# A change to a kernel

A Trainium2 kernel in Tile for eight cores. Each change is traced through the code before it is run; then its result is given, and at the end why.

## The inputs

From the reference program:

~~~python
kernel_name = 'mk_seq_preln_d1_jaxref_r8_403096'
~~~

The reference program's inputs, by name, type and shape, before any split over the cores:

~~~text
L0_attn_inputs: bfloat16 [8, 1024, 128]
L0_attn_ln_gamma: bfloat16 [128]
L0_attn_ln_beta: bfloat16 [128]
L0_attn_Wq: bfloat16 [16, 16]
L0_attn_bq: bfloat16 [16]
L0_attn_Wk: bfloat16 [16, 16]
L0_attn_bk: bfloat16 [16]
L0_attn_Wv: bfloat16 [16, 16]
L0_attn_bv: bfloat16 [16]
L0_attn_Wp: bfloat16 [16, 16]
L0_attn_u_bias: bfloat16 [8, 16]
L0_attn_v_bias: bfloat16 [8, 16]
L0_attn_Wo: bfloat16 [128, 128]
L0_attn_bo: bfloat16 [128]
L0_ffn_Wr1: bfloat16 [128, 64]
L0_ffn_br1: bfloat16 [64]
L0_ffn_ln_scale: bfloat16 [64]
L0_ffn_ln_bias: bfloat16 [64]
L0_ffn_Wr2: bfloat16 [64, 8]
L0_ffn_br2: bfloat16 [8]
L0_ffn_W1: bfloat16 [8, 128, 1024]
L0_ffn_b1: bfloat16 [8, 1024]
L0_ffn_W2: bfloat16 [8, 512, 128]
L0_ffn_b2: bfloat16 [8, 128]
~~~

## The kernel

This version passes the check below.

~~~python
import math
import numpy as np
import concourse.bass as bass
import concourse.tile as tile
from concourse import mybir
BF = mybir.dt.bfloat16
F32 = mybir.dt.float32
AF = mybir.ActivationFunctionType
OP = mybir.AluOpType
AX = mybir.AxisListType
S, E, H, DH, NT = 1024, 128, 8, 16, 8
NEX, FF = 8, 512
ISC = 1.0 / math.sqrt(128.0)
NPRE = 0
BOUND2 = 64.0 * 75.0 * 75.0
def input_shard_spec():
    return {"L0_attn_inputs": (("core_a", "core_b", "hbm"), None, None)}
def _consts():
    import ml_dtypes
    bf = ml_dtypes.bfloat16
    p = np.arange(128)
    h, c = p // 16, p % 16
    ident = np.eye(128)
    bd = (h[:, None] == h[None, :]).astype(float)
    P0 = np.zeros((128, 2, 128))
    P1 = np.zeros((128, 2, 128))
    P2 = np.zeros((128, 2, 128))
    for i in range(128):
        g, hl = divmod(h[i], 4)
        P0[i, g, 32 * hl + c[i]] = 1
        P1[i, g, 32 * hl + 16 + c[i]] = 1
        if c[i] % 2 == 1:
            P2[i, g, 32 * hl + 16 + c[i] - 1] = -1
        else:
            P2[i, g, 32 * hl + 16 + c[i] + 1] = 1
    selE = np.zeros((128, 4))
    for r in range(128):
        if r % 32 < 16:
            selE[r, r // 32] = 1
    M = (p[:, None] > p[None, :]).astype(float)
    emask = np.ones((128, 64))
    emask[127, 56:64] = 0
    Mp = np.eye(128)
    Mp[0, :] = -1
    Mp[:, 0] = 0
    oneh = np.zeros((128, 1024))
    for e in range(8):
        oneh[e, 128 * e:128 * e + 128] = 1
    sel8 = np.zeros((128, 8))
    sel8[p, h] = 1
    small = np.concatenate(
        [ident, bd, P1.reshape(128, 256), P2.reshape(128, 256),
         -P2.reshape(128, 256), P0.reshape(128, 256), M, selE, emask, Mp, oneh, sel8], axis=1)
    offs = {}
    o = 0
    for n, w in [("ident", 128), ("bd", 128), ("P1", 256), ("P2", 256), ("P2n", 256), ("P0", 256),
                 ("M", 128), ("selE", 4), ("emask", 64), ("Mp", 128), ("oneh", 1024), ("sel8", 8)]:
        offs[n] = (o, w)
        o += w
    div = np.exp(np.arange(0, E, 2, dtype=np.float32) * np.float32(-math.log(10000.0) / E)).astype(np.float64)
    w = div[p // 2]
    n = np.arange(1026)
    C = np.cos(w[:, None] * n)
    Sn = np.sin(w[:, None] * n)
    PE = np.where((p % 2 == 0)[:, None], Sn, C)[:, :1024]
    trig = np.stack([C[:, 1023::-1], Sn[:, 1023::-1], C[:, 1:1025], Sn[:, 1:1025], PE])
    return small.astype(bf), offs, trig.astype(bf), ident.astype(np.float32)
def kernel(tc, ins, outs):
    nc = tc.nc
    out = outs[0][:, :, :]
    I = {k.replace("L0_attn_", "a_").replace("L0_ffn_", "f_"): v[(slice(None),) * len(v.shape)] for k, v in ins.items()}
    V, A, G, T, SY = nc.vector, nc.scalar, nc.gpsimd, nc.tensor, nc.sync
    small_np, offs, trig_np, id32_np = _consts()
    small_d = nc.inline_tensor(small_np, name="csmall")
    trig_d = nc.inline_tensor(trig_np, name="ctrig")
    id32_d = nc.inline_tensor(id32_np, name="cid32")
    from contextlib import ExitStack
    with ExitStack() as ctx:
        pool = ctx.enter_context(tc.sbuf_pool(name="pers", bufs=1))
        ps = ctx.enter_context(tc.psum_pool(name="ps", bufs=1))
        def sc(shape, dt=F32):
            return ps.tile(shape, dt, name="sc", tag="sc", bufs=3)
        def acc(shape, dt=F32):
            return ps.tile(shape, dt, name="acc", tag="acc", bufs=1)
        def cxt(shape, dt=F32):
            return ps.tile(shape, dt, name="cx", tag="cx", bufs=1)
        def t_(shape, dt, name):
            return pool.tile(shape, dt, name=name, tag=name)
        work = ctx.enter_context(tc.sbuf_pool(name="work", bufs=1))
        eps = t_([128, 4], F32, "eps")
        G.memset(eps[:, 0:1], 1e-10)
        G.memset(eps[:, 1:2], 1e-6)
        G.memset(eps[:, 2:3], 1e-5)
        G.memset(eps[:, 3:4], 1.0)
        junk = t_([128, 8], F32, "junk")
        A.activation(out=junk[:, 0:1], in_=eps[:, 3:4], func=AF.Sqrt)
        x_sb = t_([128, NT, E], BF, "x_sb")
        xv = I["a_inputs"][0].rearrange("(h p t) e -> h p t e", h=2, p=128)
        for hf in range(2):
            SY.dma_start(out=x_sb[:, 4 * hf:4 * hf + 4], in_=xv[hf])
        cs = t_([128, small_np.shape[1]], BF, "cs")
        wrep = t_([128, 4, 16], BF, "wrep")
        A.dma_start(out=cs[:, 0:256], in_=small_d[:, 0:256])
        for i, k in enumerate(["Wq", "Wk", "Wv", "Wp"]):
            A.dma_start(out=wrep[:, i, :], in_=I["a_" + k].unsqueeze(0).broadcast_to([8, 16, 16]))
        cols = t_([128, 6], BF, "cols")
        for i, k in enumerate(["ln_gamma", "ln_beta"]):
            SY.dma_start(out=cols[:, i:i + 1], in_=I["a_" + k].unsqueeze(1))
        for i, k in enumerate(["u_bias", "v_bias"]):
            SY.dma_start(out=cols[:, 2 + i:3 + i], in_=I["a_" + k].rearrange("h d -> (h d)").unsqueeze(1))
        for i, k in enumerate(["bq", "bk"]):
            G.dma_start(out=cols[:, 4 + i:5 + i], in_=I["a_" + k].unsqueeze(1).unsqueeze(0).broadcast_to([8, 16, 1]))
        trigs = [work.tile([128, 1024], BF, name="trig%d" % i, tag="gg", bufs=4) for i in range(4)] + [t_([128, 1024], BF, "trig4")]
        SY.dma_start(out=trigs[4][:], in_=trig_d[4])
        SY.dma_start(out=cs[:, 256:], in_=small_d[:, 256:])
        for i in range(4):
            SY.dma_start(out=trigs[i][:], in_=trig_d[i])
        def con(n):
            o, w = offs[n]
            return cs[:, o:o + w]
        bvb = t_([128, 16], BF, "bvb")
        SY.dma_start(out=bvb[:], in_=I["a_bv"].partition_broadcast(128))
        bob = t_([128, 128], BF, "bob")
        SY.dma_start(out=bob[:], in_=I["a_bo"].partition_broadcast(128))
        wo = t_([128, 128], BF, "wo")
        SY.dma_start(out=wo[:], in_=I["a_Wo"][:, :])
        id32 = t_([128, 128], F32, "id32")
        SY.dma_start(out=id32[:], in_=id32_d[:, :])
        rb = t_([128, 3, 64], BF, "rb")
        for i, k in enumerate(["br1", "ln_scale", "ln_bias"]):
            SY.dma_start(out=rb[:, i, :], in_=I["f_" + k].partition_broadcast(128))
        br2b = t_([128, 8], BF, "br2b")
        SY.dma_start(out=br2b[:], in_=I["f_br2"].partition_broadcast(128))
        wr1 = t_([128, 64], BF, "wr1")
        SY.dma_start(out=wr1[:], in_=I["f_Wr1"][:, :])
        wr2b = t_([128, 8], BF, "wr2b")
        for i in range(2):
            SY.dma_start(out=wr2b[64 * i:64 * i + 64, :], in_=I["f_Wr2"][:, :])
        b2s = t_([8, 128], BF, "b2s")
        SY.dma_start(out=b2s[:], in_=I["f_b2"][:, :])
        big = pool.tile([128, 16384], BF, name="w1r", tag="big", bufs=1)
        w1 = big[:, 0:8192].rearrange("p (e f) -> p e f", e=NEX)
        SY.dma_start(out=w1, in_=I["f_W1"].rearrange("e d f -> d e f"))
        w1c = big[:, 8192:16384].rearrange("p (e f) -> p e f", e=NEX)
        SY.dma_start(out=w1c, in_=I["f_W1"][:, 0, :].partition_broadcast(128))
        w2 = t_([128, NEX, 4, 128], BF, "w2")
        SY.dma_start(out=w2[:], in_=I["f_W2"].rearrange("e (c f) d -> f e c d", f=128))
        ident = con("ident")
        bd3 = con("bd").rearrange("p (h d) -> p h d", h=8)
        wbd = t_([128, 4, 8, 16], BF, "wbd")
        wpad = t_([128, 2, 8, 32], BF, "wpad")
        G.memset(wpad[:], 0.0)
        def wexp(dst, i):
            G.tensor_tensor(out=dst, in0=bd3, in1=wrep[:, i, :].unsqueeze(1).broadcast_to([128, 8, 16]), op=OP.mult)
        wexp(wbd[:, 0], 0)
        wexp(wpad[:, 1, :, 0:16], 1)
        wexp(wbd[:, 3], 3)
        wexp(wpad[:, 0, :, 0:16], 0)
        wexp(wbd[:, 2], 2)
        def ln_stats(src, t0, t1, st, mv):
            for t in range(t0, t1):
                V.bn_stats(out=st[:, t, :], in_=src[:, t, :])
            for t in range(t0, t1):
                V.bn_aggr(out=mv[:, t, :], in_=st[:, t, :])
        st0 = t_([128, NT, 6], F32, "st0")
        mv0 = t_([128, NT, 2], F32, "mv0")
        r0 = t_([128, NT], F32, "r0")
        zq = work.tile([128, 2048], BF, name="zq", tag="gT", bufs=3)
        z = zq[:, 0:1024].rearrange("p (t e) -> p t e", t=NT)
        xnT = t_([128, 1032], BF, "xnT")
        colf = t_([128, 8], F32, "colf")
        colb = t_([128, 2], BF, "colb")
        G.memset(xnT[:, 1024:1032], 0.0)
        for hf in range(2):
            ts = slice(4 * hf, 4 * hf + 4)
            ln_stats(x_sb, 4 * hf, 4 * hf + 4, st0, mv0)
            A.activation(out=r0[:, ts], in_=mv0[:, ts, 1], func=AF.Sqrt, scale=1.0 + 1e-5, bias=eps[:, 0:1])
            V.reciprocal(out=r0[:, ts], in_=r0[:, ts])
            for t in range(4 * hf, 4 * hf + 4):
                V.tensor_scalar(out=z[:, t], in0=x_sb[:, t], scalar1=mv0[:, t, 0:1], scalar2=r0[:, t:t + 1], op0=OP.subtract, op1=OP.mult)
            if hf == 0:
                V.tensor_copy(out=colf[:, 0:6], in_=cols[:])
                V.tensor_tensor(out=colf[:, 6:7], in0=colf[:, 4:5], in1=colf[:, 3:4], op=OP.add)
                V.tensor_tensor(out=colb[:, 0:1], in0=colf[:, 4:5], in1=colf[:, 2:3], op=OP.add)
                V.tensor_copy(out=colb[:, 1:2], in_=colf[:, 5:6])
            zp = sc([128, 4, 128], BF)
            for t in range(4):
                T.transpose(zp[:, t], z[:, 4 * hf + t], ident)
            A.activation(out=xnT[:, 512 * hf:512 * hf + 512].rearrange("e (p t) -> e t p", t=4), in_=zp[:], func=AF.Identity,
                         scale=colf[:, 0:1], bias=colf[:, 1:2])
        A.activation(out=junk[:, 1:2], in_=r0[:, 7:8], func=AF.Exp)
        wpT_ps = sc([128, 128], BF)
        T.transpose(wpT_ps[:], wbd[:, 3].rearrange("p h d -> p (h d)"), ident)
        wpT = t_([128, 128], BF, "wpT")
        V.tensor_copy(out=wpT[:], in_=wpT_ps[:])
        qh = zq[:, 1024:2048]
        a = t_([128, 1032], BF, "a")
        G.memset(a[:, 1024:1032], 0.0)
        tCA = work.tile([128, 1032], BF, name="tCA", tag="pt", bufs=8)
        tSA = work.tile([128, 1032], BF, name="tSA", tag="pt", bufs=8)
        tCB = work.tile([128, 1032], BF, name="tCB", tag="pt", bufs=8)
        tSB = work.tile([128, 1032], BF, name="tSB", tag="pt", bufs=8)
        G.memset(tCB[:, 1024:1032], 0.0)
        G.memset(tSB[:, 1024:1032], 0.0)
        QA = t_([128, 2, 1024], BF, "QA")
        QB = t_([128, 2, 1024], BF, "QB")
        K = t_([128, 2, 1032], BF, "K")
        G.memset(K[:, :, 1024:1032], 0.0)
        pbias = t_([128, 2, 2], F32, "pbias")
        def P(n, g):
            return con(n)[:, 128 * g:128 * g + 128]
        def wg(i, g):
            return wpad[:, i, 4 * g:4 * g + 4].rearrange("p h d -> p (h d)")
        H2 = [slice(0, 512), slice(512, 1024)]
        for sl in H2:
            qp = sc([128, 512])
            T.matmul(qp[:], lhsT=wbd[:, 0].rearrange("p h d -> p (h d)"), rhs=xnT[:, sl], start=True, stop=True)
            A.activation(out=qh[:, sl], in_=qp[:], func=AF.Identity, bias=colf[:, 6:7])
            ap_ = sc([128, 512])
            T.matmul(ap_[:], lhsT=wpT[:], rhs=qh[:, sl], start=True, stop=True)
            A.activation(out=a[:, sl], in_=ap_[:], func=AF.Copy)
            V.tensor_tensor(out=tCA[:, sl], in0=a[:, sl], in1=trigs[0][:, sl], op=OP.mult)
            V.tensor_tensor(out=tSA[:, sl], in0=a[:, sl], in1=trigs[1][:, sl], op=OP.mult)
        pb_ps = sc([128, 2, 2])
        for g in range(2):
            T.matmul(pb_ps[:, g, :], lhsT=P("P0", g), rhs=colb[:], start=(g == 0), stop=True, skip_group_check=True)
        V.tensor_copy(out=pbias[:], in_=pb_ps[:])
        for sl in H2:
            V.tensor_tensor(out=tSB[:, sl], in0=a[:, sl], in1=trigs[3][:, sl], op=OP.mult)
            V.tensor_tensor(out=tCB[:, sl], in0=a[:, sl], in1=trigs[2][:, sl], op=OP.mult)
        def projK(g, hf, eng=None):
            sl = H2[hf]
            kp = (sc if eng is not None else acc)([128, 512])
            T.matmul(kp[:], lhsT=wg(1, g), rhs=xnT[:, sl], start=True, stop=False)
            T.matmul(kp[:], lhsT=P("P1", g), rhs=trigs[4][:, sl], start=False, stop=True)
            if eng is not A:
                V.tensor_scalar(out=K[:, g, sl], in0=kp[:], scalar1=pbias[:, g, 1:2], scalar2=None, op0=OP.add)
            else:
                A.activation(out=K[:, g, sl], in_=kp[:], func=AF.Identity, bias=pbias[:, g, 1:2])
        def projQ(g, A_, hf, eng=None):
            sl = H2[hf]
            qp = (sc if eng is not None else acc)([128, 512])
            rs = sl if A_ else slice(512 * hf + 1, 512 * hf + 513)
            T.matmul(qp[:], lhsT=wg(0, g), rhs=xnT[:, sl], start=True, stop=False)
            T.matmul(qp[:], lhsT=P("P1", g), rhs=(tCA if A_ else tCB)[:, rs], start=False, stop=False)
            T.matmul(qp[:], lhsT=P("P2" if A_ else "P2n", g), rhs=(tSA if A_ else tSB)[:, rs], start=False, stop=True)
            dst = (QA if A_ else QB)[:, g, sl]
            if eng is None:
                V.tensor_scalar(out=dst, in0=qp[:], scalar1=pbias[:, g, 0:1], scalar2=None, op0=OP.add)
            else:
                A.activation(out=dst, in_=qp[:], func=AF.Identity, bias=pbias[:, g, 0:1])
        for hf in range(2):
            projK(0, hf, V)
        for hf in range(2):
            projQ(0, False, hf, A)
        for hf in range(2):
            projQ(0, True, hf, A)
        Vt = t_([128, NT, 8, 32], BF, "Vt")
        Vs = t_([128, NT, 8, 16], BF, "Vs")
        G.memset(Vt[:], 0.0)
        G.memset(Vt[:, :, :, 16:17], 1.0)
        wv = wbd[:, 2].rearrange("p h d -> p (h d)")
        bv4 = bvb[:].unsqueeze(1).broadcast_to([128, 32, 16])
        def projV(s, hfs=(0, 1), al=None):
            for hf in hfs:
                vp = (al or acc)([128, 4, 128])
                for t in range(4):
                    if s == 0:
                        cl = xnT[:, 512 * hf + 128 * t:512 * hf + 128 * t + 128]
                    else:
                        cl = xnT[:, 512 * hf + t + 1:512 * hf + t + 510:4]
                    T.matmul(vp[:, t], lhsT=cl, rhs=wv, start=(t == 0), stop=True, skip_group_check=True)
                dst = Vt[:, 4 * hf:4 * hf + 4, :, 0:16] if s == 0 else Vs[:, 4 * hf:4 * hf + 4]
                V.tensor_tensor(out=dst.rearrange("p t h d -> p (t h) d"), in0=vp[:].rearrange("p t (h d) -> p (t h) d", h=8), in1=bv4, op=OP.add)
        projV(0, al=sc)
        prod = t_([128, 2, 1024], BF, "prod")
        Es = t_([128, NT, 8], F32, "Es")
        xbo = t_([128, NT, 128], F32, "xbo")
        x2 = t_([128, NT, 128], F32, "x2")
        Mi = t_([128, 128], mybir.dt.int16, "Mi")
        V.tensor_copy(out=Mi[:], in_=con("M"))
        Mb = Mi[:].unsqueeze(1).broadcast_to([128, 8, 128])
        sdp = {}
        G.tensor_tensor(out=xbo[:], in0=x_sb[:], in1=bob[:].unsqueeze(1).broadcast_to([128, NT, 128]), op=OP.add)
        def sd_prod(g):
            V.tensor_tensor(out=prod[:, g], in0=QA[:, g], in1=K[:, g, 1:1025], op=OP.mult)
        def sd_mm():
            ep = acc([128, NT, 8])
            sdp[0] = ep
            for t in range(NT):
                o = 512 * (t // 4) + t % 4
                for g in range(2):
                    T.matmul(ep[:, t, 4 * g:4 * g + 4], lhsT=prod[:, g, o:o + 509:4], rhs=con("selE"), start=(t == 0 and g == 0), stop=True, skip_group_check=True)
            A.activation(out=Es[:], in_=ep[:], func=AF.Exp, scale=ISC)
        def sd_mask():
            V.tensor_tensor(out=Es[:], in0=Es[:], in1=con("emask").rearrange("p (t h) -> p t h", t=NT), op=OP.mult)
        sqt = {}
        sqs = {}
        nrm = t_([128, 4], F32, "nrm")
        nr1 = t_([1, 4], F32, "nr1")
        flag = t_([1, 1], mybir.dt.int32, "flag")
        def bound_sq(i):
            src = [a[:, 0:1024], QA[:, 0], QA[:, 1], K[:, 0, 0:1024], K[:, 1, 0:1024]][i]
            if i // 2 not in sqt:
                sqt[i // 2] = work.tile([128, 2048], BF, name="sq", tag="gT", bufs=3)
            sqs[i] = sqt[i // 2][:, 1024 * (i % 2):1024 * (i % 2) + 1024]
            V.tensor_tensor(out=sqs[i], in0=src, in1=src, op=OP.mult)
        bps = {}
        def bound_mm():
            bp = acc([128, 3, 8, 8])
            for t in range(NT):
                for i in range(5):
                    o = ((i + 1) // 2, 4 * ((i + 1) % 2)) if i else (0, 0)
                    w = 4 if i else 8
                    T.matmul(bp[:, o[0], t, o[1]:o[1] + w], lhsT=sqs[i][:, 128 * t:128 * t + 128], rhs=con("selE") if i else con("sel8"),
                             start=(t == 0 and i == 0), stop=True, skip_group_check=True)
            V.tensor_reduce(out=nrm[:, 0:3], in_=bp[:].rearrange("p i t h -> p i (t h)"), op=OP.max, axis=AX.X)
        def bound_fin():
            np_ = acc([1, 3, 128])
            for i in range(3):
                T.transpose(np_[:, i], nrm[:, i:i + 1], id32[:])
            V.tensor_reduce(out=nr1[:, 0:3], in_=np_[:], op=OP.max, axis=AX.X)
            V.tensor_tensor(out=nr1[:, 1:2], in0=nr1[:, 1:2], in1=nr1[:, 2:3], op=OP.mult)
            V.scalar_tensor_tensor(out=nr1[:, 3:4], in0=nr1[:, 0:1], scalar=8.0, in1=nr1[:, 1:2], op0=OP.mult, op1=OP.add)
            V.tensor_scalar(out=flag[:], in0=nr1[:, 3:4], scalar1=BOUND2, scalar2=None, op0=OP.is_le)
        w1p = t_([128, NEX, 2 * FF], BF, "w1p")
        def prep_w1(e, j):
            sl_ = slice(512 * j, 512 * j + 512)
            G.tensor_tensor(out=w1p[:, e, sl_], in0=w1[:, e, sl_], in1=w1c[:, e, sl_], op=OP.subtract)
            if j == 1:
                SY.dma_start(out=w1p[0:1, e], in_=I["f_b1"][e:e + 1, :])
        def segs_of(qf, kt):
            d = kt - 4 * qf
            if 0 <= d < 4:
                sg = []
                if d > 0:
                    sg.append((QB, 0, 0, 128 * d))
                if d < 3:
                    sg.append((QA, 128 * d, 128 * (d + 1), 512 - 128 * (d + 1)))
                return sg, 384
            return [(QA if d < 0 else QB, 0, 0, 512)], 512
        pts = {}
        def score_mm(qf, g, kt, prs):
            q0 = 512 * qf
            segs, n = segs_of(qf, kt)
            sps = {pr: sc([128, 2, 512]) for pr in prs}
            for si, (Qx, po, qo, w) in enumerate(segs):
                for pr in prs:
                    for j in range(2):
                        rr = slice(64 * pr + 32 * j, 64 * pr + 32 * j + 32)
                        T.matmul(sps[pr][:, j, po:po + w], lhsT=K[rr, g, 128 * kt:128 * kt + 128], rhs=Qx[rr, g, q0 + qo:q0 + qo + w],
                                 start=(si == 0), stop=True, skip_group_check=True)
            return sps
        def score_exp(qf, g, kt, pr, sp):
            n = segs_of(qf, kt)[1]
            pt_ = work.tile([128, 1032], BF, name="pt", tag="pt", bufs=8)
            pt = pt_[:, 0:1024].rearrange("p (j q) -> p j q", j=2)
            A.activation(out=pt[:, :, 0:n], in_=sp[:, :, 0:n], func=AF.Exp, scale=ISC)
            qc = 128 * kt - 1 - 512 * qf
            if 0 <= qc < 512:
                G.memset(pt[0:1, :, qc:qc + 1], 0.0)
            pts[qf, g, kt, 2 * pr] = pt[:, 0]
            pts[qf, g, kt, 2 * pr + 1] = pt[:, 1]
        def diag_mm(qf, g, pr):
            q0 = 512 * qf
            sb_ = sc([128, 2, 512])
            sa_ = sc([128, 2, 512])
            for tl, Qx in ((sb_, QB), (sa_, QA)):
                for t in range(4):
                    for j in range(2):
                        rr = slice(64 * pr + 32 * j, 64 * pr + 32 * j + 32)
                        tt = slice(q0 + 128 * t, q0 + 128 * t + 128)
                        T.matmul(tl[:, j, 128 * t:128 * t + 128], lhsT=K[rr, g, tt], rhs=Qx[rr, g, tt], start=(t == 0), stop=True, skip_group_check=True)
            V.copy_predicated(out=sa_[:].rearrange("p j (t q) -> p (j t) q", t=4), mask=Mb, data=sb_[:].rearrange("p j (t q) -> p (j t) q", t=4))
            return sa_
        def diag_exp(qf, g, pr, sa_):
            pt = work.tile([128, 8, 128], BF, name="ptd", tag="ptd", bufs=4)
            A.activation(out=pt[:].rearrange("p a q -> p (a q)"), in_=sa_[:].rearrange("p j q -> p (j q)"), func=AF.Exp, scale=ISC)
            G.affine_select(out=pt[:], in_=pt[:], pattern=[[0, 8], [-1, 128]], compare_op=OP.not_equal, fill=0.0, base=-1, channel_multiplier=1)
            for j in range(2):
                pts[qf, g, "d", 2 * pr + j] = pt[:, 4 * j:4 * j + 4].rearrange("p t q -> p (t q)")
        cxs = {}
        cTs = {}
        def pv(qf, g, u, first, last):
            if first:
                cxs[qf, g] = cxt([128, 512])
            cx = cxs[qf, g]
            if u == "d":
                sgl = [(4 * qf + t, 128 * t, 128 * t, 128) for t in range(4)]
            else:
                sgl = [(u, po, qo, w) for (_, po, qo, w) in segs_of(qf, u)[0]]
            for si, (kt, po, qo, w) in enumerate(sgl):
                for hl in range(4):
                    T.matmul(cx[32 * hl:32 * hl + 32, qo:qo + w], lhsT=Vt[:, kt, 4 * g + hl, :], rhs=pts[qf, g, u, hl][:, po:po + w],
                             start=(first and si == 0), stop=last, skip_group_check=True)
            if last:
                if g == 0:
                    cTs[qf] = work.tile([128, 2, 512], BF, name="cT", tag="cT", bufs=2)
                V.tensor_copy(out=cTs[qf][:, g], in_=cx[:])
        cnT = [t_([128, 4, 128], BF, "cnT%d" % i) for i in range(2)]
        def post_a(qf):
            for _ in post_ag(qf):
                pass
        def post_ag(qf):
            cT = cTs[qf]
            ts = slice(4 * qf, 4 * qf + 4)
            ev = work.tile([128, 4, 8, 16], F32, name="ev", tag="ev", bufs=2)
            G.tensor_tensor(out=ev[:].rearrange("p t h d -> p (t h) d"), in0=Vs[:, ts].rearrange("p t h d -> p (t h) d"),
                            in1=Es[:, ts].rearrange("p t h -> p (t h)").unsqueeze(2).broadcast_to([128, 32, 16]), op=OP.mult)
            ctp = acc([128, 4, 8, 32], BF)
            for t in range(4):
                for g in range(2):
                    T.transpose(ctp[:, t, 4 * g:4 * g + 4].rearrange("p h d -> p (h d)"), cT[:, g, t:t + 509:4], ident)
            den = work.tile([128, 4, 8], F32, name="den", tag="den", bufs=2)
            V.tensor_tensor(out=den[:], in0=ctp[:, :, :, 16], in1=Es[:, ts], op=OP.add)
            V.reciprocal(out=den[:], in_=den[:])
            yield
            V.tensor_tensor(out=ev[:].rearrange("p t h d -> p (t h) d"), in0=ctp[:, :, :, 0:16].rearrange("p t h d -> p (t h) d"),
                            in1=ev[:].rearrange("p t h d -> p (t h) d"), op=OP.add)
            cn = work.tile([128, 4, 128], BF, name="cn", tag="cn", bufs=2)
            V.tensor_tensor(out=cn[:].rearrange("p t (h d) -> p (t h) d", h=8), in0=ev[:].rearrange("p t h d -> p (t h) d"),
                            in1=den[:].rearrange("p t h -> p (t h)").unsqueeze(2).broadcast_to([128, 32, 16]), op=OP.mult)
            yield
            cnp = acc([128, 4, 128], BF)
            for t in range(4):
                T.transpose(cnp[:, t], cn[:, t], ident)
            V.tensor_copy(out=cnT[qf][:], in_=cnp[:])
        mhalf = t_([128, 64], F32, "mhalf")
        G.memset(mhalf[:], -0.5)
        wr1f = t_([128, 64], F32, "wr1f")
        V.tensor_copy(out=wr1f[:], in_=wr1[:])
        wr2 = t_([128, 2, 8], F32, "wr2")
        G.memset(wr2[:], 0.0)
        for i in range(2):
            V.tensor_scalar(out=wr2[64 * i:64 * i + 64, i], in0=wr2b[64 * i:64 * i + 64, :], scalar1=0.5, scalar2=None, op0=OP.mult)
        zT1 = [t_([128, 512], BF, "zT1_%d" % i) for i in range(2)]
        wTs = [t_([8, 512], BF, "wTs_%d" % i) for i in range(2)]
        R = {}
        def rt(n, shape, dt=F32):
            return work.tile(shape, dt, name=n, tag=n, bufs=1)
        def rsqrt4(dst, src, e):
            V.tensor_scalar(out=dst, in0=src, scalar1=e, scalar2=None, op0=OP.add)
            G.tensor_tensor(out=dst, in0=dst, in1=mhalf[:, 0:4], op=OP.pow)
        def post_b(hf):
            ts = slice(4 * hf, 4 * hf + 4)
            op_ = acc([128, 4, 128])
            for t in range(4):
                T.matmul(op_[:, t], lhsT=cnT[hf][:, t], rhs=wo[:], start=(t == 0), stop=True, skip_group_check=True)
            V.tensor_tensor(out=x2[:, ts], in0=op_[:], in1=xbo[:, ts], op=OP.add)
        def rbb(i):
            return rb[:, i, :].unsqueeze(1).broadcast_to([128, 4, 64])
        def router(hf):
            for _ in router_g(hf):
                pass
        def router_g(hf):
            st2, mv2, r2 = rt("st2", [128, 4, 6]), rt("mv2", [128, 4, 2]), rt("r2", [128, 4])
            z2 = rt("z2", [128, 4, 128])
            xh = x2[:, 4 * hf:4 * hf + 4]
            ln_stats(xh, 0, 4, st2, mv2)
            rsqrt4(r2[:], mv2[:, :, 1], 1e-5)
            yield
            for t in range(4):
                V.tensor_scalar(out=z2[:, t], in0=xh[:, t], scalar1=mv2[:, t, 0:1], scalar2=r2[:, t:t + 1], op0=OP.subtract, op1=OP.mult)
            yield
            zp = acc([128, 4, 128])
            for t in range(4):
                T.transpose(zp[:, t], z2[:, t], id32[:])
            zf = rt("zf", [128, 4, 128])
            V.tensor_copy(out=zf[:], in_=zp[:])
            V.tensor_copy(out=zT1[hf][:], in_=zf[:].rearrange("p a b -> p (a b)"))
            G.memset(zT1[hf][0:1, :], 1.0)
            yield
            hp = acc([128, 4, 64])
            for t in range(4):
                T.matmul(hp[:, t], lhsT=zf[:, t], rhs=wr1f[:], start=(t == 0), stop=True, skip_group_check=True)
            hs = rt("hs", [128, 4, 64])
            V.tensor_tensor(out=hs[:], in0=hp[:], in1=rbb(0), op=OP.add)
            st3, mv3, r3 = rt("st3", [128, 4, 6]), rt("mv3", [128, 4, 2]), rt("r3", [128, 4])
            ln_stats(hs, 0, 4, st3, mv3)
            rsqrt4(r3[:], mv3[:, :, 1], 1e-6)
            yield
            for t in range(4):
                V.tensor_scalar(out=hs[:, t], in0=hs[:, t], scalar1=mv3[:, t, 0:1], scalar2=r3[:, t:t + 1], op0=OP.subtract, op1=OP.mult)
            V.tensor_tensor(out=hs[:], in0=hs[:], in1=rbb(1), op=OP.mult)
            V.tensor_tensor(out=hs[:], in0=hs[:], in1=rbb(2), op=OP.add)
            h3 = rt("h3", [128, 4, 64])
            V.tensor_tensor(out=h3[:], in0=hs[:], in1=hs[:], op=OP.mult)
            V.tensor_scalar(out=h3[:], in0=h3[:], scalar1=0.7978845608028654 * 0.044715, scalar2=0.7978845608028654, op0=OP.mult, op1=OP.add)
            V.tensor_tensor(out=h3[:], in0=h3[:], in1=hs[:], op=OP.mult)
            yield
            A.activation(out=h3[:], in_=h3[:], func=AF.Tanh)
            yield
            V.scalar_tensor_tensor(out=hs[:], in0=h3[:], scalar=1.0, in1=hs[:], op0=OP.add, op1=OP.mult)
            yield
            gp = acc([128, 2, 128])
            for t in range(2):
                T.transpose(gp[:, t], hs[:, 2 * t:2 * t + 2].rearrange("p a b -> p (a b)"), id32[:])
            gTr = rt("gTr", [128, 2, 128])
            V.tensor_copy(out=gTr[:], in_=gp[:])
            yield
            lp = acc([128, 4, 8])
            for t in range(2):
                T.matmul(lp[:, 2 * t:2 * t + 2], lhsT=gTr[:, t], rhs=wr2[:], start=(t == 0), stop=True, skip_group_check=True)
            lg, top = rt("lg", [128, 4, 8]), rt("top", [128, 4, 8])
            V.tensor_tensor(out=lg[:], in0=lp[:], in1=br2b[:].unsqueeze(1).broadcast_to([128, 4, 8]), op=OP.add)
            for t in range(4):
                V.max(out=top[:, t], in_=lg[:, t])
            dm = rt("dm", [128, 4, 2])
            V.tensor_tensor(out=dm[:, :, 0], in0=top[:, :, 0], in1=top[:, :, 1], op=OP.subtract)
            yield
            A.activation(out=dm[:, :, 0], in_=dm[:, :, 0], func=AF.Tanh, scale=0.5)
            yield
            V.tensor_scalar(out=dm[:, :, 1], in0=dm[:, :, 0], scalar1=-0.5, scalar2=0.5, op0=OP.mult, op1=OP.add)
            V.tensor_scalar(out=dm[:, :, 0], in0=dm[:, :, 0], scalar1=0.5, scalar2=0.5, op0=OP.mult, op1=OP.add)
            m1, m2 = rt("m1", [128, 4, 8]), rt("m2", [128, 4, 8])
            for m, k in ((m1, 0), (m2, 1)):
                V.tensor_tensor(out=m[:], in0=lg[:], in1=top[:, :, k:k + 1].broadcast_to([128, 4, 8]), op=OP.is_equal)
                V.tensor_tensor(out=m[:], in0=m[:], in1=dm[:, :, k:k + 1].broadcast_to([128, 4, 8]), op=OP.mult)
            V.tensor_tensor(out=m1[:], in0=m1[:], in1=m2[:], op=OP.add)
            yield
            wp_ = acc([8, 4, 128])
            for t in range(4):
                T.transpose(wp_[:, t], m1[:, t], id32[:])
            V.tensor_copy(out=wTs[hf][:], in_=wp_[:].rearrange("p a b -> p (a b)"))
        ze = {}
        def gate(hf, e):
            bp = acc([128, 512])
            T.matmul(bp[:], lhsT=con("oneh")[0:8, 128 * e:128 * e + 128], rhs=wTs[hf][:], start=True, stop=True)
            z = work.tile([128, 512], BF, name="ze", tag="ze", bufs=3)
            V.tensor_tensor(out=z[:], in0=bp[:], in1=zT1[hf][:], op=OP.mult)
            ze[hf, e] = z
        hxt = pool.tile([128, 16384], BF, name="hx", tag="big", bufs=1)
        hx = hxt[:, 0:4096 * max(NPRE, 1)].rearrange("p (e j c q) -> p e j c q", e=max(NPRE, 1), j=2, c=4)
        def pre(e, j, c):
            if j == 0 and (0, e) not in ze:
                gate(0, e)
            xp = acc([128, 512])
            T.matmul(xp[:], lhsT=w1p[:, e, 512 * j + 128 * c:512 * j + 128 * c + 128], rhs=(zT1[0] if j else ze[0, e])[:], start=True, stop=True)
            V.tensor_copy(out=hx[:, e, j, c], in_=xp[:])
        def keep_busy(w=512):
            dp = acc([128, 512])
            T.matmul(dp[:, 0:w], lhsT=ident, rhs=cs[:, 0:w], start=True, stop=True)
        ys = {}
        def second(hf, e, gT, cs_):
            yp = ys[hf]
            for t in range(4):
                for c in cs_:
                    T.matmul(yp[:, t], lhsT=gT[:, c, 128 * t:128 * t + 128], rhs=w2[:, e, c], start=False, stop=(e == NEX - 1 and c == 3), skip_group_check=True)
        def begin(hf):
            ys[hf] = cxt([128, 4, 128])
            for t in range(4):
                T.matmul(ys[hf][:, t], lhsT=wTs[hf][:, 128 * t:128 * t + 128], rhs=b2s[:], start=(t == 0), stop=False, skip_group_check=True)
        def gtile():
            return work.tile([128, 2048], BF, name="gT", tag="gT", bufs=3)[:].rearrange("p (c q) -> p c q", c=4)
        def expert_pre(e):
            gT = gtile()
            for cc in range(2):
                gg = work.tile([128, 1024], BF, name="gg", tag="gg", bufs=4)[:].rearrange("p (c q) -> p c q", c=2)
                A.activation(out=gg, in_=hx[:, e, 1, 2 * cc:2 * cc + 2], func=AF.Gelu_apprx_tanh)
                V.tensor_tensor(out=gT[:, 2 * cc:2 * cc + 2], in0=gg, in1=hx[:, e, 0, 2 * cc:2 * cc + 2], op=OP.mult)
            second(0, e, gT, range(4))
        def expert(hf, e):
            if (hf, e) not in ze:
                gate(hf, e)
            gT = gtile()
            for cc in range(2):
                xg = sc([128, 2, 512])
                for j in range(2):
                    c = 2 * cc + j
                    T.matmul(xg[:, j], lhsT=w1p[:, e, 512 + 128 * c:640 + 128 * c], rhs=zT1[hf][:], start=True, stop=True)
                gg = work.tile([128, 1024], BF, name="gg", tag="gg", bufs=4)[:].rearrange("p (c q) -> p c q", c=2)
                A.activation(out=gg, in_=xg[:], func=AF.Gelu_apprx_tanh)
                xl = sc([128, 2, 512])
                for j in range(2):
                    c = 2 * cc + j
                    T.matmul(xl[:, j], lhsT=w1p[:, e, 128 * c:128 * c + 128], rhs=ze[hf, e][:], start=True, stop=True)
                V.tensor_tensor(out=gT[:, 2 * cc:2 * cc + 2], in0=xl[:], in1=gg, op=OP.mult)
            return gT
        mine = t_([128, NT * 128], BF, "mine")
        every = [t_([128, 8, 512], BF, "every")] * 2
        def finish(hf):
            sl = slice(512 * hf, 512 * hf + 512)
            V.tensor_tensor(out=mine[:, sl].rearrange("p (t e) -> p t e", t=4), in0=ys[hf][:], in1=x2[:, 4 * hf:4 * hf + 4], op=OP.add)
            with tc.collective(replica_groups=[list(range(8))], shared_outs=[every[hf][:]], sems=1) as cc:
                (recv,) = cc.sems
                cc.remote_dma_broadcast_einops(every[hf][:], mine[:, sl], remote_sem=recv, repeat="R p f -> S p R f")
                cc.wait_inc(recv, 16, acquire=[every[hf][:]])
            SY.dma_start(out=out.rearrange("r (h p t) e -> h p r (t e)", h=2, p=128)[hf], in_=every[hf][:])
        units = []
        for qf in range(2):
            for g in range(2):
                kts = [4, 5, 6, 7, 0, 1, 2, 3] if qf == 0 else [0, 1, 2, 3, 4, 5, 6, 7]
                for i, kt in enumerate(kts):
                    units.append((qf, g, kt, i))
        with tc.manual_schedule():
            half0 = []
            for f, args in [(projK, ()), (projQ, (False,)), (projQ, (True,))]:
                for hf in range(2):
                    half0.append((f, (1,) + args + (hf,)))
            w1l = [(prep_w1, (i // 2, i % 2)) for i in range(16)]
            half0 = dict(enumerate(half0))
            half0.update({6: (projV, (1, (0,))), 7: (projV, (1, (1,))), 9: (sd_mm, ()), 12: (bound_mm, ()), 14: (bound_fin, ())})
            dve0 = {0: (bound_sq, (0,)), 1: (bound_sq, (1,)), 2: (sd_prod, (0,)), 3: (bound_sq, (3,)),
                    7: (sd_prod, (1,)), 8: (bound_sq, (2,)), 9: (bound_sq, (4,)), 10: (sd_mask, ())}
            pre_l = [(e, 1, c) for e in range(NPRE) for c in range(4)] + [(e, 0, c) for e in range(NPRE) for c in range(4)]
            def stage0():
                yield from post_ag(0)
                yield
                post_b(0)
                yield from router_g(0)
            chain = None
            zready = wready = False
            steps = 0
            pend = []
            dlast = None
            for n, (qf, g, kt, i) in enumerate(units):
                if dlast is None:
                    sps = score_mm(qf, g, kt, (0, 1))
                    for pr in range(2):
                        score_exp(qf, g, kt, pr, sps[pr])
                else:
                    sp0 = score_mm(qf, g, kt, (0,))[0]
                    score_exp(qf, g, kt, 0, sp0)
                    diag_exp(*dlast)
                    dlast = None
                    sp1 = score_mm(qf, g, kt, (1,))[1]
                    score_exp(qf, g, kt, 1, sp1)
                while len(pend) > 1:
                    pv(*pend.pop(0))
                pend.append((qf, g, kt, i == 0, False))
                if i == 7:
                    pend.insert(len(pend) - 1, (qf, g, "d", False, False))
                    pend[-1] = (qf, g, kt, False, True)
                if n == 17:
                    chain = stage0()
                if chain is not None and next(chain, "end") == "end":
                    chain = None
                    wready = True
                if 4 <= n and w1l:
                    f, args = w1l.pop(0)
                    f(*args)
                for d in (half0, dve0):
                    if n in d:
                        f, args = d.pop(n)
                        f(*args)
                if n >= 23:
                    for _ in range(-(-len(pre_l) // (32 - n))):
                        if pre_l and (pre_l[0][1] == 1 or wready):
                            pre(*pre_l.pop(0))
                if i in (1, 4):
                    dlast = (qf, g, i // 3, diag_mm(qf, g, i // 3))
            while pend:
                pv(*pend.pop(0))
            for a_ in pre_l:
                pre(*a_)
            if chain is not None:
                for _ in chain:
                    pass
            assert not half0
        post_a(1)
        rv = nc.values_load(flag[0:1, 0:1], min_val=0, max_val=1)
        with tc.If(rv < 1):
            MM = hxt[:, 0:2048].bitcast(mybir.dt.int16)
            DD = hxt[:, 2048:4096].bitcast(mybir.dt.int16)
            G.memset(MM, 1)
            G.memset(DD, 0)
            G.affine_select(out=MM, in_=MM, pattern=[[1, 2048]], compare_op=OP.is_gt, fill=0, base=-1024, channel_multiplier=-1)
            G.affine_select(out=DD, in_=DD, pattern=[[1, 2048]], compare_op=OP.not_equal, fill=1, base=-1025, channel_multiplier=-1)
            cnn = hxt[:, 4096:5120].rearrange("p (t e) -> p t e", t=NT)
            for qt in range(NT):
                qs = slice(128 * qt, 128 * qt + 128)
                ms = slice(1024 - 128 * qt, 2048 - 128 * qt)
                cc8 = work.tile([128, 8], F32, name="cc8", tag="cc8", bufs=2)
                cp = acc([128, 8])
                for g in range(2):
                    T.matmul(cp[:, 4 * g:4 * g + 4], lhsT=prod[:, g, qs], rhs=con("selE"), start=(g == 0), stop=True, skip_group_check=True)
                V.tensor_copy(out=cc8[:], in_=cp[:])
                for h in range(H):
                    g, hl = divmod(h, 4)
                    rr = slice(32 * hl, 32 * hl + 32)
                    sA, sB = sc([128, 1024]), sc([128, 1024])
                    for tl, Qx in ((sA, QA), (sB, QB)):
                        for sl in H2:
                            T.matmul(tl[:, sl], lhsT=Qx[rr, g, qs], rhs=K[rr, g, sl], start=True, stop=True)
                    sS = work.tile([128, 2048], BF, name="sS", tag="gT", bufs=3)[:].bitcast(F32)
                    V.tensor_copy(out=sS, in_=sA[:])
                    V.copy_predicated(out=sS, mask=MM[:, ms], data=sB[:])
                    V.copy_predicated(out=sS, mask=DD[:, ms], data=cc8[:, h:h + 1].broadcast_to([128, 1024]))
                    mx = work.tile([128, 2], F32, name="mx", tag="mx", bufs=2)
                    V.tensor_reduce(out=mx[:, 0:1], in_=sS, op=OP.max, axis=AX.X)
                    V.tensor_scalar(out=mx[:, 0:1], in0=mx[:, 0:1], scalar1=-ISC, scalar2=None, op0=OP.mult)
                    pb = hxt[:, 5120:6144]
                    A.activation(out=pb, in_=sS, func=AF.Exp, scale=ISC, bias=mx[:, 0:1], accum_out=mx[:, 1:2])
                    V.reciprocal(out=mx[:, 1:2], in_=mx[:, 1:2])
                    pp = acc([128, 8, 128], BF)
                    for kt in range(8):
                        T.transpose(pp[:, kt], pb[:, 128 * kt:128 * kt + 128], ident)
                    pT = hxt[:, 6144:7168].rearrange("p (k q) -> p k q", k=8)
                    V.tensor_copy(out=pT, in_=pp[:])
                    co = acc([128, 16])
                    for kt in range(8):
                        T.matmul(co[:], lhsT=pT[:, kt], rhs=Vt[:, kt, h, 0:16], start=(kt == 0), stop=(kt == 7))
                    V.tensor_scalar(out=cnn[:, qt, 16 * h:16 * h + 16], in0=co[:], scalar1=mx[:, 1:2], scalar2=None, op0=OP.mult)
            for hf in range(2):
                cp2 = acc([128, 512], BF)
                for t in range(4):
                    T.transpose(cp2[:, 128 * t:128 * t + 128], cnn[:, 4 * hf + t], ident)
                V.tensor_copy(out=cnT[hf][:], in_=cp2[:].rearrange("e (p t) -> e t p", t=4))
            post_b(0)
            router(0)
            for e in range(NPRE):
                ze.pop((0, e))
                for r in range(8):
                    pre(e, r // 4, r % 4)
        A.activation(out=junk[0:1, 3:4], in_=cnT[1][0:1, 0, 0:1], func=AF.Gelu_apprx_tanh)
        post_b(1)
        begin(0)
        for e in range(NPRE):
            expert_pre(e)
            if e == 0:
                router(1)
        prev = None
        todo = [(0, e) for e in range(NPRE, NEX)] + [(1, e) for e in range(NEX)]
        if NPRE == 0:
            router(1)
        for hf, e in todo:
            gT = expert(hf, e)
            if prev is not None:
                second(*prev, range(4))
                if prev[1] == NEX - 1:
                    finish(prev[0])
                    begin(1)
            prev = (hf, e, gT)
        second(*prev, range(4))
        finish(1)
~~~

## The check

Each version is built for the chip and then run in the instruction-level simulator with its race detector on. The run must end, and the outputs must be finite and agree with the reference within bounds. A version can fail by a data race, a semaphore race, a deadlock, NaN or inf, wrong values, a read of memory that it has not written, or a refusal by the build. The simulator fills memory that was never written with NaN and refuses most reads of bytes that still belong to an earlier tile. Tile gives a tile its slot at its first write; tiles of one tag take their slots in the order in which the code first writes them, while other ready work may be reordered; a deadlock over slots is found when the kernel is built.

## Change 1, to the kernel above

~~~diff
--- before.py
+++ after.py
@@ -398,15 +398,19 @@
                     cTs[qf] = work.tile([128, 2, 512], BF, name="cT", tag="cT", bufs=2)
                 V.tensor_copy(out=cTs[qf][:, g], in_=cx[:])
         cnT = [t_([128, 4, 128], BF, "cnT%d" % i) for i in range(2)]
+        evs = [t_([128, 4, 8, 16], F32, "ev%d" % i) for i in range(2)]
+        def sd_ev(qf):
+            ts = slice(4 * qf, 4 * qf + 4)
+            ev = evs[qf]
+            G.tensor_tensor(out=ev[:].rearrange("p t h d -> p (t h) d"), in0=Vs[:, ts].rearrange("p t h d -> p (t h) d"),
+                            in1=Es[:, ts].rearrange("p t h -> p (t h)").unsqueeze(2).broadcast_to([128, 32, 16]), op=OP.mult)
         def post_a(qf):
             for _ in post_ag(qf):
                 pass
         def post_ag(qf):
             cT = cTs[qf]
             ts = slice(4 * qf, 4 * qf + 4)
-            ev = work.tile([128, 4, 8, 16], F32, name="ev", tag="ev", bufs=2)
-            G.tensor_tensor(out=ev[:].rearrange("p t h d -> p (t h) d"), in0=Vs[:, ts].rearrange("p t h d -> p (t h) d"),
-                            in1=Es[:, ts].rearrange("p t h -> p (t h)").unsqueeze(2).broadcast_to([128, 32, 16]), op=OP.mult)
+            ev = evs[qf]
             ctp = acc([128, 4, 8, 32], BF)
             for t in range(4):
                 for g in range(2):
@@ -414,7 +418,6 @@
             den = work.tile([128, 4, 8], F32, name="den", tag="den", bufs=2)
             V.tensor_tensor(out=den[:], in0=ctp[:, :, :, 16], in1=Es[:, ts], op=OP.add)
             V.reciprocal(out=den[:], in_=den[:])
-            yield
             V.tensor_tensor(out=ev[:].rearrange("p t h d -> p (t h) d"), in0=ctp[:, :, :, 0:16].rearrange("p t h d -> p (t h) d"),
                             in1=ev[:].rearrange("p t h d -> p (t h) d"), op=OP.add)
             cn = work.tile([128, 4, 128], BF, name="cn", tag="cn", bufs=2)
@@ -524,7 +527,7 @@
             V.tensor_copy(out=wTs[hf][:], in_=wp_[:].rearrange("p a b -> p (a b)"))
         ze = {}
         def gate(hf, e):
-            bp = acc([128, 512])
+            bp = sc([128, 512])
             T.matmul(bp[:], lhsT=con("oneh")[0:8, 128 * e:128 * e + 128], rhs=wTs[hf][:], start=True, stop=True)
             z = work.tile([128, 512], BF, name="ze", tag="ze", bufs=3)
             V.tensor_tensor(out=z[:], in0=bp[:], in1=zT1[hf][:], op=OP.mult)
@@ -601,7 +604,7 @@
             half0 = dict(enumerate(half0))
             half0.update({6: (projV, (1, (0,))), 7: (projV, (1, (1,))), 9: (sd_mm, ()), 12: (bound_mm, ()), 14: (bound_fin, ())})
             dve0 = {0: (bound_sq, (0,)), 1: (bound_sq, (1,)), 2: (sd_prod, (0,)), 3: (bound_sq, (3,)),
-                    7: (sd_prod, (1,)), 8: (bound_sq, (2,)), 9: (bound_sq, (4,)), 10: (sd_mask, ())}
+                    7: (sd_prod, (1,)), 8: (bound_sq, (2,)), 9: (bound_sq, (4,)), 10: (sd_mask, ()), 13: (sd_ev, (0,)), 20: (sd_ev, (1,))}
             pre_l = [(e, 1, c) for e in range(NPRE) for c in range(4)] + [(e, 0, c) for e in range(NPRE) for c in range(4)]
             def stage0():
                 yield from post_ag(0)
@@ -657,7 +660,6 @@
                 for _ in chain:
                     pass
             assert not half0
-        post_a(1)
         rv = nc.values_load(flag[0:1, 0:1], min_val=0, max_val=1)
         with tc.If(rv < 1):
             MM = hxt[:, 0:2048].bitcast(mybir.dt.int16)
@@ -666,7 +668,10 @@
             G.memset(DD, 0)
             G.affine_select(out=MM, in_=MM, pattern=[[1, 2048]], compare_op=OP.is_gt, fill=0, base=-1024, channel_multiplier=-1)
             G.affine_select(out=DD, in_=DD, pattern=[[1, 2048]], compare_op=OP.not_equal, fill=1, base=-1025, channel_multiplier=-1)
-            cnn = hxt[:, 4096:5120].rearrange("p (t e) -> p t e", t=NT)
+            cnn = hxt[:, 4096:4352].rearrange("p (h d) -> p h d", h=8)
+            G.memset(cnn, 0.0)
+            G.memset(cnn[:, :, 16:17], 1.0)
+            G.memset(Es[:], 0.0)
             for qt in range(NT):
                 qs = slice(128 * qt, 128 * qt + 128)
                 ms = slice(1024 - 128 * qt, 2048 - 128 * qt)
@@ -700,31 +705,42 @@
                     co = acc([128, 16])
                     for kt in range(8):
                         T.matmul(co[:], lhsT=pT[:, kt], rhs=Vt[:, kt, h, 0:16], start=(kt == 0), stop=(kt == 7))
-                    V.tensor_scalar(out=cnn[:, qt, 16 * h:16 * h + 16], in0=co[:], scalar1=mx[:, 1:2], scalar2=None, op0=OP.mult)
-            for hf in range(2):
-                cp2 = acc([128, 512], BF)
-                for t in range(4):
-                    T.transpose(cp2[:, 128 * t:128 * t + 128], cnn[:, 4 * hf + t], ident)
-                V.tensor_copy(out=cnT[hf][:], in_=cp2[:].rearrange("e (p t) -> e t p", t=4))
+                    V.tensor_scalar(out=cnn[:, h, 0:16], in0=co[:], scalar1=mx[:, 1:2], scalar2=None, op0=OP.mult)
+                cp2 = acc([128, 2, 128], BF)
+                for g in range(2):
+                    T.transpose(cp2[:, g], cnn[:, 4 * g:4 * g + 4].rearrange("p h d -> p (h d)"), ident)
+                V.tensor_copy(out=cTs[qt // 4][:, :, 128 * (qt % 4):128 * (qt % 4) + 128], in_=cp2[:])
+            sd_ev(0)
+            sd_ev(1)
+            post_a(0)
             post_b(0)
             router(0)
             for e in range(NPRE):
                 ze.pop((0, e))
                 for r in range(8):
                     pre(e, r // 4, r % 4)
-        A.activation(out=junk[0:1, 3:4], in_=cnT[1][0:1, 0, 0:1], func=AF.Gelu_apprx_tanh)
-        post_b(1)
+        A.activation(out=junk[0:1, 3:4], in_=cTs[1][0:1, 0, 0:1], func=AF.Gelu_apprx_tanh)
+        def stage1():
+            yield from post_ag(1)
+            yield
+            post_b(1)
+            yield from router_g(1)
+        chain = stage1()
         begin(0)
         for e in range(NPRE):
             expert_pre(e)
-            if e == 0:
-                router(1)
+            for _ in range(3):
+                next(chain, None)
         prev = None
         todo = [(0, e) for e in range(NPRE, NEX)] + [(1, e) for e in range(NEX)]
-        if NPRE == 0:
-            router(1)
         for hf, e in todo:
+            if hf == 1 and e == 0:
+                for _ in chain:
+                    pass
             gT = expert(hf, e)
+            if hf == 0:
+                for _ in range(2):
+                    next(chain, None)
             if prev is not None:
                 second(*prev, range(4))
                 if prev[1] == NEX - 1:
~~~

### Trace

1. Hunks in diff order.
 - `evs` replaces the rotating `ev` tag (bufs=2) with two persistent F32 tiles [128,4,8,16], and new `sd_ev(qf)` holds the GpSimd product of `Vs` and `Es`.
 - `post_ag` takes `ev = evs[qf]` and loses its first `yield`.
 - `gate` takes its PSUM tile from `sc` (3 slots) instead of `acc` (1 slot).
 - `dve0` gains `13: (sd_ev, (0,))` and `20: (sd_ev, (1,))`.
 - `post_a(1)` before the `If` is removed.
 - Inside the `If`, `cnn` is now 256 columns as [128,8,32], with memsets of `cnn` and `Es`. The per-`qt` result goes into `cTs[qt // 4]`, and then `sd_ev(0)`, `sd_ev(1)`, `post_a(0)` run.
 - After the `If`, the dummy Gelu reads `cTs[1]`, and `stage1()` is stepped twice per expert of half 0 and drained before half 1.

2. Space. One `ev` is 4·8·16·4 = 2048 bytes per partition. The old tag held two and the new code holds two, so SBUF does not grow. PSUM: an `sc` slot is sized by [128,2,512] F32 = 4 KiB = 2 banks, so three take 6, plus one each for `acc` and `cx`: 8 banks. The gate's 2 KiB tile and `cp2` at 2·128·2 = 512 bytes fit existing slots.

3. Are `Vs` and `Es` written before `sd_ev(0)` at n=13? `projV(1,(0,))` and `projV(1,(1,))` run at n=6 and 7 and write both halves of `Vs`. `sd_mm` at n=9 writes all of `Es`, and `sd_mask` at n=10 multiplies it. Both precede 13 and 20. The loop covers n=0..31, so both new entries are popped. The operands are all SBUF, legal for GpSimd, and same-engine and cross-engine waits come from tile access history. On the GpSimd queue the product stands between `prep_w1` calls and `pt` memsets, and its inputs need nothing issued later, so manual order makes no cycle.

4. Does `stage0` still start on a finished `cTs[0]`? At n=15 `pend` becomes [n14, "d", n15]. n=16 pops two and appends; n=17 pops the n15 entry with `last=True`, whose `V.tensor_copy(out=cTs[qf][:, g], in_=cx[:])` fills g=1. `chain = stage0()` follows in that same trip. `evs[0]` was written at 13. The add `ev = ctp + ev` in place reads and writes the same F32 tile elementwise, as before.

5. Does removing the `yield` leave a PSUM tile open? `ctp` is now written and read three times inside one segment, so the single `acc` slot can release before `cnp`. Segments of `stage0`: `post_ag` yields once, `stage0` once, `router_g` eleven times, giving 13 yields and a fourteenth call that ends. Starting at n=17 it ends at n=30, within the loop, and a drain stands behind it. `half0` uses of `acc` ended at n=14 and `pre_l` is empty with `NPRE = 0`.

6. Can the `sc` gate block itself? In `expert`, `gate` writes `bp`, V reads it into `z`; then `xg` is written and read by ACT, `xl` by V. Each tile's last reader is written in the code before the tile three places later is first written. No holder waits for a later tile of the tag. The V instruction has one PSUM operand (`bp`), the other being `zT1` in SBUF, which the Trainium skill's PSUM page allows: a second PSUM tensor input would read as zeros. Nothing refuses it.

7. `stage1` by hand. Call 1 (expert (0,0)): `ctp`, `den`, `cn`. Call 2: `cnp` into `cnT[1]`. Call 3 (expert 1): `post_b(1)`, LN statistics. Middle, calls 7 and 8 (expert 3): normalisation up to the cubic factor, then the Tanh. Call 14 (expert 6): `wp_` into `wTs[1]`. Half 0 has 8 experts, 16 calls, so the two left return None. The explicit drain at `hf == 1 and e == 0` precedes `expert(1, 0)`, which reads `wTs[1]` and `zT1[1]`; `begin(1)` comes later in that same trip. No read comes before its writer.

8. Can interleaving deadlock `acc` or `cx`? With `gate` moved to `sc`, only the chain uses `acc` after the `If`. In `router_g`, `zp`, `hp`, `gp`, `lp`, `wp_` each have their readers in the same segment. `begin(0)` holds `cx` until `finish(0)`; `stage1` never calls `cxt`, and `begin(1)` follows `finish(0)`. `begin(0)` reads `wTs[0]`, written by the drained stage0. The tags `st2`, `z2`, `hs` and so on have bufs=1, and their half-0 users all precede half 1 in the code. `gT` has 3 slots: expert e+1's tile is written while e's awaits `second`, two live. Every hold closes ahead of the first write that needs its slot.

9. Does the second half's `post_b(1)` collide with half 0? It writes `x2[:, 4:8]`, while `finish(0)` reads `x2[:, 0:4]`. `cnT[1]`, `zT1[1]`, `wTs[1]` are separate tiles. Disjoint bytes in every case.

10. The fallback branch. `hxt[:, 4096:4352]` is 256 = 8·32 columns, clear of `MM`/`DD` (0..4095), `pb` (5120..6143) and `pT` (6144..7167). The memsets fill all 32 columns of each head, column 16 with 1.0; then `cnn[:, h, 0:16]` gets the normalised context. Transposing heads 4g..4g+3 gives rows 32·hl+c, exactly the layout `pv` leaves. First trip qt=0 fills columns 0..127 of `cTs[0]`; qt=3, 384..511; qt=7, 384..511 of `cTs[1]`. Both halves are complete.

11. Does the value agree there? With `Es` zero, `sd_ev` gives 0, `den` = 1+0, and `ev` is the context unchanged. `post_ag` reads columns `t:t+509:4`, the same (p t) order the old `"e (p t) -> e t p"` undid. `post_a(0)` rebuilds `cnT[0]`, and `stage1` later rebuilds half 1 from `cTs[1]`. The stale in-place sum in `evs[0]` is overwritten by `sd_ev(0)` before reuse. Operands check: `cp2` is bf16 written by transposes in unit-step even runs, the form that the skill's PSUM page says lands in place, and V evacuates it. GpSimd touches SBUF only.

12. Path not taken: `evs[1]` comes from n=20 and is modified once by `post_ag(1)`; `Es[:, 4:8]` is the masked one. `cTs[1]` is finished by the `while pend` tail with its `last=True` entry, so the dummy Gelu and `post_ag(1)` read written bytes. `post_a(1)` removed takes away `cnT[1]`'s early writer, but its only remaining reader is `post_b(1)`, which follows `yield from post_ag(1)`. The flag load no longer has that work ahead of it, yet depends only on `flag` from n=14.

13. The collective lines are untouched; `finish(0)` still precedes `finish(1)`, with `mine` halves disjoint. How the collective protects `every` lies in unprinted builder code that this diff does not alter.

14. Weighing. No definite fault was found. The riskiest new access is the in-place use of persistent `evs[1]` across the `If` and the interleaved `stage1`; it closes on `20: (sd_ev, (1,))` and, in the branch, on `sd_ev(1)` after `G.memset(Es[:], 0.0)`. The next risk is the slot order of `acc` beside the experts, closed by `bp = sc([128, 512])`. The forecast is that the version builds and agrees with the reference.

Verdict before the run: it passes the check (chance of passing: 88 in 100).

### Result

The version passed the check.

## Why change 1 passed

A near version read memory that it had not written, or went out of bounds:

~~~text
concourse.bass_interp.WorkerFailure: Worker process crashed during simulation: 1 (exit code 1), 2 (exit code 1), 3 (exit code 1), 4 (exit code 1), 5 (exit code 1), 6 (exit code 1), 7 (exit code 1), 8 (exit code 1)
Worker 1 raised RuntimeError: Attempt to read data for sbuf tensor ev_3735 (id: 304) accessed memory that's potentially conflicting with
- ev_1012 (line 404, id: 128)
(The other workers' errors are in this exception's `raised`, and on stderr.)
~~~

From that version to this one:

~~~diff
--- before.py
+++ after.py
@@ -399,11 +399,10 @@
                 V.tensor_copy(out=cTs[qf][:, g], in_=cx[:])
         cnT = [t_([128, 4, 128], BF, "cnT%d" % i) for i in range(2)]
-        evs = {}
+        evs = [t_([128, 4, 8, 16], F32, "ev%d" % i) for i in range(2)]
         def sd_ev(qf):
             ts = slice(4 * qf, 4 * qf + 4)
-            ev = work.tile([128, 4, 8, 16], F32, name="ev", tag="ev", bufs=2)
+            ev = evs[qf]
             G.tensor_tensor(out=ev[:].rearrange("p t h d -> p (t h) d"), in0=Vs[:, ts].rearrange("p t h d -> p (t h) d"),
                             in1=Es[:, ts].rearrange("p t h -> p (t h)").unsqueeze(2).broadcast_to([128, 32, 16]), op=OP.mult)
-            evs[qf] = ev
         def post_a(qf):
             for _ in post_ag(qf):
~~~

The likeliest break was `evs[1]` crossing `with tc.If(rv < 1)`. The arm's Python always runs when the program is built, so its call `sd_ev(1)` is traced whether or not the chip takes the arm. In the near version `sd_ev` made a fresh `work.tile(..., tag="ev", bufs=2)` and rebound `evs[qf] = ev`. After the join, `post_ag(1)` in `stage1` therefore named the tile made inside the arm. If the arm is skipped, nothing writes that tile, and its slot still holds an earlier `ev`. The message says this: the read for `ev_3735` met bytes of `ev_1012`. It names no reader; the likely one is the in-place add of `ctp` and `ev` in `post_ag(1)`, with the arm not taken.

Here `evs = [t_([128, 4, 8, 16], F32, "ev%d" % i) for i in range(2)]` makes two persistent tiles, and `ev = evs[qf]` binds nothing new. Both paths write the same bytes: n=20 by `20: (sd_ev, (1,))`, and the arm again if taken. In the starting kernel `post_ag` made and wrote its own `ev`, and `post_a(1)` ran before the `If`. The deciding rule, that a tile read after the join must be written on the path taken, comes from the code and the message.

The trace in hindsight. The forecast was right. Step 12 decided it, with "Path not taken: `evs[1]` comes from n=20", and step 14 ranked that access first. It did not spell out that the arm's Python is traced even when the arm is skipped, which is what broke the near version. Step 5 miscounts the reads of `ctp`: V reads it twice, for `den` and for the in-place add into `ev`, since `reciprocal` and the `cn` product read only `den` and `ev`; both reads stand in one segment, so its conclusion holds. Recounted: 1 + 1 + 11 = 13 yields, so the call at n=30 ends `stage0`; `stage1` ends on call 14 of 16; PSUM 3·2 + 1 + 1 = 8 banks. The pass settles the `acc` and `sc` slot order and the readers of `cnT[1]`. The values of steps 10 and 11 rest on the code alone, since the arm was likely not run. Step 13 left unprinted collective code open.

To carry over. When a helper called both before and inside a conditional arm hands a tile to code after the join, check that the name bound there is a tile written on the untaken path as well.
